# A change to a kernel

A Trainium2 kernel in raw Bass. Each change is traced through the code before it is run; then its result is given, and at the end why.

## The inputs

From the reference program:

~~~python
kernel_name = 'mk_decoder_preln_d2_seqx_r4_e1f229'
~~~

The reference program's inputs, by name, type and shape:

~~~text
x: float32 [8, 512, 256]
ctx_1024: float32 [8, 64, 256]
mask_Bx1xSxS2_bk1: bool [8, 1, 512, 64]
L0_attn_w_q: float32 [256, 1024]
L0_attn_w_k: float32 [256, 1024]
L0_attn_w_v: float32 [256, 1024]
L0_attn_w_proj: float32 [1024, 256]
L0_attn_b_proj: float32 [256]
L0_attn_ln_gamma: float32 [256]
L0_attn_ln_beta: float32 [256]
L0_xattn_Wq: float32 [256, 256]
L0_xattn_bq: float32 [256]
L0_xattn_Wk: float32 [256, 256]
L0_xattn_bk: float32 [256]
L0_xattn_Wv: float32 [256, 256]
L0_xattn_bv: float32 [256]
L0_ffn_W1: float32 [8, 1024, 256]
L0_ffn_b1: float32 [8, 1024]
L0_ffn_W2: float32 [8, 256, 1024]
L0_ffn_b2: float32 [8, 256]
L1_attn_gate_norm_w: float32 [256]
L1_attn_gate_in_norm_w: float32 [256]
L1_attn_gate_w: float32 [8, 256]
L1_attn_gp_norm_w: float32 [8, 256]
L1_attn_gp_w: float32 [8, 1024, 256]
L1_attn_dp_norm_w: float32 [8, 512]
L1_attn_dp_w: float32 [8, 256, 512]
L1_xattn_Wq: float32 [256, 256]
L1_xattn_bq: float32 [256]
L1_xattn_Wk: float32 [256, 256]
L1_xattn_bk: float32 [256]
L1_xattn_Wv: float32 [256, 256]
L1_xattn_bv: float32 [256]
L1_xattn_Wo: float32 [256, 256]
L1_xattn_bo: float32 [256]
L1_ffn_w1: float32 [1024, 256]
L1_ffn_b1: float32 [1024]
L1_ffn_w2: float32 [256, 1024]
L1_ffn_b2: float32 [256]
~~~

## The kernel

This version passes the check below. Parts that the changes do not touch are left out, as marked.

~~~python
from contextlib import ExitStack
import numpy as np
import concourse.bass as bass
from concourse import mybir
F32 = mybir.dt.float32
F16 = mybir.dt.float16
BF16 = mybir.dt.bfloat16
I32 = mybir.dt.int32
U32 = mybir.dt.uint32
U8 = mybir.dt.uint8
ALU = mybir.AluOpType
ACT = mybir.ActivationFunctionType
# ... lines 13 to 17 left out
B, S, D = 8, 512, 256
# ... lines 19 to 141 left out
def self_attention(core, x, w_q, w_k, w_v, w_proj, b_proj, gamma, beta):
# ... lines 143 to 152 left out
    with ExitStack() as ctx:
# ... lines 154 to 212 left out
        VALUES = {1: (1, 0), 3: (1, 1), 5: (1, 2), 7: (1, 3), 12: (0, 0), 13: (0, 1), 14: (0, 2), 15: (0, 3)}
# ... lines 214 to 216 left out
        in_order = []
        for h in range(H):
            in_order.append(("qk", h))
            if h == TURN_ROWS:
                in_order += [("rows", c) for c in range(DC)]
            in_order.append(("proj", h) if h % 2 == 0 else ("turn", h))
            if h in VALUES:
                in_order.append(("v", VALUES[h]))
        bank_of = {job: n % 2 for n, job in enumerate(in_order)}
        st_bank = lambda n: ST + (1 if n == H * KT - 1 else n % 3)
        st_free = {H * KT - 1: 2, 1: 2}
        with nc.Block() as block:
# ... lines 229 to 267 left out
            def _(pe):
# ... lines 269 to 308 left out
                def rows(c, pair):
                    s = c % 2
                    if pair == 0:
# ... lines 312 to 315 left out
                    for j in (2 * pair, 2 * pair + 1):
# ... lines 317 to 411 left out
                for pair, (half, t) in enumerate(FIRST_V):
                    rows(0, pair)
# ... lines 414 to 525 left out
            def _(dve):
# ... lines 527 to 555 left out
                def row_max(c, pair):
                    dve.wait_ge(row_full, 1)
                    dve.sem_inc(row_full, -1)
                    nc.vector.tensor_reduce(top[:, c % 2, 2 * pair:2 * pair + 2], ps[:, ROW:ROW + 2, :], AX.X,
                                            ALU.max).then_inc(row_taken, 1)
                    if pair % 2:
# ... lines 562 to 707 left out
                for pair, (half, t) in enumerate(FIRST_V):
                    row_max(0, pair)
# ... lines 710 to 815 left out
        self.core, self.bank = core, bank
# ... lines 817 to 841 left out
    def turn_chunk(self, c, bank=None):
        nc, ps, bank = self.core.nc, self.core.ps, self.bank if bank is None else bank
# ... lines 844 to 850 left out
    def chunk_out(self, act, c, bank=None):
# ... lines 852 to 855 left out
class GateRows:
    E, K = 8, 2
    SEQUENCES = (3, B - 3)
# ... lines 859 to 864 left out
        E, K, T = self.E, self.K, self.ROOM_T
# ... lines 866 to 872 left out
        self.probs, self.hot, self.before = (sb(n, [P, T, E]) for n in ("probs", "hot", "before"))
# ... lines 874 to 955 left out
    def slots(self, dve, h, bank, bank_free=None):
        nc, ps, E, n = self.core.nc, self.core.ps, self.E, self.TILES[h]
        N = n * E
        place, before, hot, sums = (x[:, 0:n] for x in (self.place, self.before, self.hot, self.sums))
        dve.wait_ge(self.counts_full, 1)
        dve.sem_inc(self.counts_full, -1)
        upto_count = ps[:, bank, 0:N].rearrange("p (t e) -> p t e", e=E)
        tile_count = ps[:, bank, N:2 * N].rearrange("p (t e) -> p t e", e=E)
        for e in range(E):
            nc.vector.tensor_tensor_scan(before[:, :, e], self.ones_col[:, 0:n], tile_count[:, :, e], 0.0, ALU.mult, ALU.add)
        dve.drain()
        nc.vector.tensor_tensor(self.carry[:, h + 1, :], self.carry[:, h, :], before[:, n - 1, :], ALU.add)
        dve.drain()
        nc.vector.tensor_tensor(before, before, tile_count, ALU.subtract)
        dve.drain()
        last = nc.vector.tensor_tensor(place, before, upto_count, ALU.add)
        if bank_free is not None:
            last.then_inc(bank_free, 1)
        dve.drain()
        nc.vector.tensor_tensor(place, place, self.each(self.carry[:, h, :], n), ALU.add)
        dve.drain()
        nc.vector.tensor_scalar(hot, place, float(self.ROOM), None, ALU.is_le)
        nc.vector.tensor_scalar(place, place, -1.0, None, ALU.add)
        dve.drain()
        nc.vector.tensor_tensor(place, place, self.each(self.base[:], n), ALU.add)
        dve.drain()
        nc.vector.tensor_tensor(place, place, hot, ALU.mult)
        dve.drain()
        for i in range(self.K):
            nc.vector.tensor_tensor(self.kept[i][:, 0:n], self.kept[i][:, 0:n], place, ALU.mult)
            dve.drain()
            nc.vector.tensor_reduce(sums, self.kept[i][:, 0:n], AX.X, ALU.add)
            dve.drain()
            nc.vector.tensor_scalar(self.slot[:, i, self.tiles(h)], sums, float(self.ROWS), None, ALU.add)
            dve.drain()
        dve.drain().then_inc(self.slots_made, 1)
# ... lines 992 to 1000 left out
def middle(core, gate, context, w_q, b_q, w_k, b_k, w_v, b_v, w_1, b_1, w_2, b_2, gate_norm, gate_in_norm, gate_w):
# ... lines 1002 to 1006 left out
    BANKS, EARLY = 8, 6
    E = gate.E
    VALUES, ROOTS, QUANTISE, GATES = 1, 2, 3, 4
    GATE_STEPS = GATES
    EARLY_PARTS = len(gate.SEQUENCES) - 1
    CHOICE = [sum(gate.SEQUENCES[:h + 1]) - 1 + GATES for h in range(EARLY_PARTS)]
    ps16 = lambda i: ps[:, i, :].bitcast(BF16)
    with ExitStack() as ctx:
# ... lines 1015 to 1051 left out
        g_v, g_a = sbg("v", [P, TT, D]), sbg("a", [P, 2, TT, D])
        g_r, g_rT = sbg("r", [P, TT, D], BF16), sbg("rT", [P, TT, DC, P], BF16)
        g_junk = sbg("junk", [P, TT * D], BF16)
        ones = sbg("ones", [P, P])
        gw, gw_below = sbg("gw", [E, D]), sbg("gw_below", [E, D])
        gw_sum, gw_mean = sbg("gw_sum", [P, 1]), sbg("gw_mean", [P, 1])
        half_up, half_down = sbg("half_up", [P, 1]), sbg("half_down", [P, 1])
        gwT = sbg("gwT", [P, DC, E], BF16)
        up, minus_up = sbg("up", [P, 1]), sbg("minus_up", [P, 1])
        semg = lambda name: core.sem(f"gate_{name}", ctx)
        gate_loaded = core.sem("gate_loaded")
        gw_part, gw_total, gw_round, gw_turned = (semg(n) for n in ("gw_part", "gw_total", "gw_round", "gw_turned"))
        v_ready, squared, per_made, u_made, zeros_made = (semg(n) for n in ("v_ready", "squared", "per_made", "u_made", "zeros_made"))
        r_made, r_turned, r_out, gates_full = (semg(n) for n in ("r_made", "r_turned", "r_out", "gates_full"))
        a_used = semg("a_used")
        loaded, b_loaded = lasting("loaded"), lasting("b_loaded")
        w_loaded, w_used, b1_used = [sem("w_loaded0"), sem("w_loaded1")], sem("w_used"), sem("b1_used")
        over = AcrossMax(core, ctx, "c_over", 3, 6, 7)
        free = [sem(f"free{i}") for i in range(BANKS)]
        w_round, v_made = sem("w_round"), sem("v_made")
        pre_full, pre_out, v_full, cols_full, cols_out = (
            sem(n) for n in ("pre_full", "pre_out", "v_full", "cols_full", "cols_out"))
        normed, rows_made, rows_turned, rows_out = (sem(n) for n in ("normed", "rows_made", "rows_turned", "rows_out"))
        sc_full, less_top, exp_pe, exp_dve = (sem(n) for n in ("sc_full", "less_top", "exp_pe", "exp_dve"))
        pT_full, pT_out, av_full = sem("pT_full"), sem("pT_out"), sem("av_full")
        f_normed, f_made, f_turned, f_out = (sem(n) for n in ("f_normed", "f_made", "f_turned", "f_out"))
        w2T_full, w2T_out, b1_set = sem("w2T_full"), sem("w2T_out"), sem("b1_set")
        pair_full, pair_out, wT_full, wT_out = (sem(n) for n in ("pair_full", "pair_out", "wT_full", "wT_out"))
        outT_full, outT_out, back_full = sem("outT_full"), sem("outT_out"), sem("back_full")
        early = ["c0", "c1", "cols", "gw", "wq", "k0", "k1"] + [f"v{i}" for i in range(B // 2)] + ["wk0", "wk1", "bk", "gwT"]
        early += ["rows00", "rows01", "scores0", "rows10", "rows11"]
        early_bank = {job: n % EARLY for n, job in enumerate(early)}
        in_order = []
        for b in range(B + GATE_STEPS):
            if b < B:
                in_order += [("pT", b), ("w2T", b, 0), ("w2T", b, 1)]
            if 1 <= b <= B:
                in_order += [("f_rows", b - 1, 0), ("f_rows", b - 1, 1)]
            if b + 1 < B:
                in_order += [("scores", b + 1)]
            if b < B:
                in_order += [("w2T", b, 2), ("w2T", b, 3), ("av", b, 0), ("av", b, 1)]
            if 0 <= b - GATES < B:
# ... lines 1095 to 1104 stand in the diff
                in_order += [("pair", b, 1)]
            if b + 2 < B:
                in_order += [("rows", b + 2, 0), ("rows", b + 2, 1)]
            if b < B:
                in_order += [("wT", b)]
            if 0 <= b - QUANTISE < B:
                in_order += [("gate_rows", b - QUANTISE)]
        bank_of = {job: n % BANKS for n, job in enumerate(in_order)}
        with nc.Block() as block:
            @block.sync
            def _(sp):
                sp.dma_start(c_rows[:], context.rearrange("b s d -> (b s) d").rearrange("(t p) d -> p t d", p=P)).then_inc(loaded, 16)
                for i, src in enumerate((w_q, w_k, w_v)):
                    sp.dma_start(w[:, i], src.rearrange("(c p) n -> p c n", p=P)).then_inc(loaded, 16)
                for dst, src in ((bq_col, b_q), (bk_col, b_k)):
                    for c in range(DC):
                        sp.dma_start(dst[:, c:c + 1], src[c * P:(c + 1) * P].unsqueeze(1)).then_inc(loaded, 16)
                sp.dma_start(bv_row[:], row_of(b_v)).then_inc(loaded, 16)
                sp.dma_start(gw[:], gate_w).then_inc(gate_loaded, 16)
                sp.dma_start(norm1[:], row_of(gate_norm)).then_inc(gate_loaded, 16)
                sp.dma_start(norm2[:], row_of(gate_in_norm)).then_inc(gate_loaded, 16)
                sp.dma_start(b1_rows[:], b_1.rearrange("g (c p) -> (g c) p", p=P)).then_inc(b_loaded, 16)
                sp.dma_start(b2_rows[:], b_2.rearrange("g (c p) -> (g c) p", p=P)).then_inc(b_loaded, 16)
                for g in range(B):
                    if g >= 2:
                        sp.wait_ge(w_used, 1)
                        sp.sem_inc(w_used, -1)
                    sp.dma_start(w2[:, g % 2], w_2[g].rearrange("(c p) o -> p c o", p=P)).then_inc(w_loaded[g % 2], 16)
                    sp.dma_start(w1[:, g % 2, :, 0:D], w_1[g].rearrange("(c p) h -> p c h", p=P)).then_inc(w_loaded[g % 2], 16)
                    if g == 1:
                        zeros = outT[:].rearrange("p c s -> p (c s)")
                        sp.wait_ge(zeros_made, 1)
                        sp.sem_inc(zeros_made, -1)
                        for e in range(E):
                            sp.dma_start(gate.inbox[e * gate.ROOM:(e + 1) * gate.ROOM, :].rearrange("(p t) d -> p (t d)", p=P),
                                         zeros).then_inc(gate.zeroed, 16)
                        sp.dma_start(gate.outbox[gate.ROWS:gate.ROWS + 1, :], zeros[0:1, 0:D]).then_inc(gate.zeroed, 16)
                sp.wait_ge(w_used, 2)
                sp.sem_inc(w_used, -2)
                sp.wait_ge(loaded, 16 * 9)
                sp.wait_ge(b_loaded, 16 * 2)
                sp.wait_ge(gate_loaded, 16 * 3)
            @block.gpsimd
# ... lines 1148 to 1165 left out
            def _(pe):
                def take(bank):
                    pe.wait_ge(free[bank], 1)
                    pe.sem_inc(free[bank], -1)
# ... lines 1170 to 1228 left out
                def pair(g, m):
                    bank = bank_of["pair", g, m]
                    if m == 0:
                        pe.wait_ge(w2T_out, 4)
                        pe.sem_inc(w2T_out, -4)
                        pe.wait_ge(b1_set, 1)
                        pe.sem_inc(b1_set, -1)
                    take(bank)
                    for c in range(FC):
                        last = nc.tensor.matmul(ps[:, bank, 0:D + 1], w2T[:, c, m * P:(m + 1) * P], w1[:, g % 2, c, :],
                                                start=(c == 0), stop=(c == FC - 1))
                    last.then_inc(pair_full, 1)
# ... lines 1241 to 1294 left out
                for bank in range(BANKS):
                    pe.sem_inc(free[bank], 1)
# ... lines 1297 to 1340 left out
                for m in range(DC):
                    take(early_bank[f"wk{m}"])
                    for c in range(DC):
                        last = nc.tensor.matmul(ps[:, early_bank[f"wk{m}"], :], wqT[:, c, m * P:(m + 1) * P], kT[:, c, :],
                                                start=(c == 0), stop=(c == DC - 1))
                    last.then_inc(pre_full, 1)
                take(early_bank["bk"])
                for c in range(DC):
                    last = nc.tensor.matmul(ps[0:1, early_bank["bk"], :], bq_col[:, c:c + 1], kT[:, c, :],
                                            start=(c == 0), stop=(c == DC - 1))
                last.then_inc(pre_full, 1)
                pe.wait_ge(gw_round, 1)
                pe.sem_inc(gw_round, -1)
                take(early_bank["gwT"])
                for c in range(DC):
                    last = nc.tensor.transpose(ps[:, early_bank["gwT"], c * E:(c + 1) * E], gw[:, c * P:(c + 1) * P], ident[0:E, 0:E])
                last.then_inc(gw_turned, 1)
                for c in range(DC):
                    rows(0, c, early_bank[f"rows0{c}"])
                pe.wait_ge(pre_out, DC + 1)
                pe.sem_inc(pre_out, -(DC + 1))
                scores(0, early_bank["scores0"])
                for c in range(DC):
                    rows(1, c, early_bank[f"rows1{c}"])
                pe.wait_ge(v_made, 1)
                pe.sem_inc(v_made, -1)
                for b in range(B + GATE_STEPS):
                    if b < B:
                        turn_weights(b)
                        turn_w2(b, 0)
                        turn_w2(b, 1)
                    if 1 <= b <= B:
                        for c in range(DC):
                            f_rows(b - 1, c)
                    if b + 1 < B:
                        scores(b + 1, bank_of["scores", b + 1])
                    if b < B:
                        turn_w2(b, 2)
                        turn_w2(b, 3)
                        values(b, 0)
                        values(b, 1)
                    if 0 <= b - GATES < B:
                        gates(b - GATES)
# ... lines 1384 to 1397 stand in the diff
                    if b < B:
                        pair(b, 1)
                    if b + 2 < B:
                        for c in range(DC):
                            rows(b + 2, c, bank_of["rows", b + 2, c])
                    if b < B:
                        turn_pair(b)
                    if 0 <= b - QUANTISE < B:
                        gate_rows(b - QUANTISE)
                for bank in range(BANKS):
                    take(bank)
            @block.scalar
            def _(act):
                def early_out(dst, src, job, column=None):
                    act.wait_ge(pre_full, 1)
                    act.sem_inc(pre_full, -1)
                    if column is None:
                        nc.scalar.activation(dst, src, ACT.Copy).then_inc(free[early_bank[job]], 1)
                    else:
                        nc.scalar.activation(dst, src, ACT.Identity, bias=column).then_inc(free[early_bank[job]], 1)
                    act.drain().then_inc(pre_out, 1)
                def normalise(b):
                    for t in range(TT):
                        n = b * TT + t
                        nc.scalar.activation(xn[:, t, :], X[:, n, :], ACT.Identity, scale=ln.rstd[:, n:n + 1], bias=shift[:, n:n + 1])
                    act.drain().then_inc(rows_made, 1)
                def f_normalise(b):
                    act.wait_ge(f_normed, 1)
                    act.sem_inc(f_normed, -1)
                    for t in range(TT):
                        nc.scalar.activation(f_xn[:, t, :], X[:, b * TT + t, :], ACT.Identity, scale=f_ln.rstd[:, t:t + 1],
                                             bias=f_shift[:, t:t + 1])
                    act.drain().then_inc(f_made, 1)
                def rows_turned_out(c, bank):
                    act.wait_ge(rows_turned, 1)
                    act.sem_inc(rows_turned, -1)
                    nc.scalar.activation(xnT[:, c, :], ps[:, bank, :], ACT.Copy).then_inc(free[bank], 1)
                    act.drain().then_inc(rows_out, 1)
                def f_rows_out(b, c):
                    bank = bank_of["f_rows", b, c]
                    act.wait_ge(f_turned, 1)
                    act.sem_inc(f_turned, -1)
                    nc.scalar.activation(f_xnT[:, c, :], ps[:, bank, :], ACT.Copy).then_inc(free[bank], 1)
# ... lines 1441 to 1449 left out
                def weights_out(b):
# ... lines 1451 to 1453 left out
                    nc.scalar.activation(probsT[:], ps[0:SK, bank, :], ACT.Copy).then_inc(free[bank], 1)
                    act.drain().then_inc(pT_out, 1)
                def w2_out(g, i):
# ... lines 1457 to 1459 left out
                    nc.scalar.activation(w2T[:, 2 * i:2 * i + 2, :].rearrange("p c h -> p (c h)"), ps[:, bank, :],
                                         ACT.Copy).then_inc(free[bank], 1)
                    act.drain().then_inc(w2T_out, 1)
                def pair_turned(g, m):
                    bank = bank_of["pair", g, m]
# ... lines 1465 to 1467 left out
                    nc.scalar.activation(bias[:, g % 2, m:m + 1], ps[:, bank, D:D + 1], ACT.Identity,
                                         bias=b2_col[:, g * DC + m:g * DC + m + 1]).then_inc(free[bank], 1)
# ... lines 1470 to 1473 left out
                def wT_turned(g):
# ... lines 1475 to 1477 left out
                    nc.scalar.activation(wT[:].rearrange("p c h -> p (c h)"), ps[:, bank, :], ACT.Copy).then_inc(free[bank], 1)
                    act.drain().then_inc(wT_out, 1)
                def outputs_out(b, m):
# ... lines 1481 to 1483 left out
                    nc.scalar.activation(outT[:, m, :], ps[:, bank, :], ACT.Identity, bias=bias[:, b % 2, m:m + 1]).then_inc(free[bank], 1)
                    act.drain().then_inc(outT_out, 1)
                def experts_rows(b):
                    for t in range(TT):
                        n = b * TT + t
                        nc.scalar.activation(gate.u[:, n, :], X[:, n, :], ACT.Identity, scale=u_factor[:, b % 2, t:t + 1],
                                             bias=u_shift[:, b % 2, t:t + 1])
                    act.drain().then_inc(u_made, 1)
# ... lines 1492 to 1500 left out
                    a = g_a[:, b % 2]
                    for t in range(TT):
                        nc.scalar.activation(a[:, t, :], a[:, t, :], ACT.Identity, scale=per[:, b % 2, t:t + 1], bias=up[:])
                    act.drain()
                    nc.scalar.activation(g_r[:].rearrange("p t d -> p (t d)"), a.rearrange("p t d -> p (t d)"), ACT.Identity,
                                         bias=minus_up[:])
                    act.drain().then_inc(r_made, 1)
                    act.drain().then_inc(a_used, 1)
                def gate_rows_out(b):
                    bank = bank_of["gate_rows", b]
                    act.wait_ge(r_turned, 1)
                    act.sem_inc(r_turned, -1)
                    nc.scalar.activation(g_rT[:].rearrange("p t c q -> p (t c q)"), ps16(bank), ACT.Copy).then_inc(free[bank], 1)
                    act.drain().then_inc(r_out, 1)
                act.wait_ge(loaded, 16 * 9)
                for c in range(DC):
                    early_out(cT[:, c, :], ps[:, early_bank[f"c{c}"], :], f"c{c}")
                act.wait_ge(cols_full, 1)
                act.sem_inc(cols_full, -1)
                cols = early_bank["cols"]
                nc.scalar.activation(b1_col[:], ps[:, cols, 0:B * FC], ACT.Copy)
                nc.scalar.activation(b2_col[:], ps[:, cols, B * FC:B * (FC + DC)], ACT.Copy).then_inc(free[cols], 1)
                act.drain().then_inc(cols_out, 1)
                early_out(wqT[:].rearrange("p c n -> p (c n)"), ps[:, early_bank["wq"], :], "wq")
                for m in range(DC):
                    early_out(kT[:, m, :], ps[:, early_bank[f"k{m}"], :], f"k{m}", bk_col[:, m:m + 1])
                for m in range(DC):
                    early_out(wk_all[:, m, :], ps[:, early_bank[f"wk{m}"], :], f"wk{m}")
                early_out(bk_row[:], ps[0:1, early_bank["bk"], :], "bk")
                act.wait_ge(normed, 1)
                act.sem_inc(normed, -1)
                normalise(0)
                for c in range(DC):
                    rows_turned_out(c, early_bank[f"rows0{c}"])
                normalise(1)
                powers(0)
                for c in range(DC):
                    rows_turned_out(c, early_bank[f"rows1{c}"])
                normalise(2)
                for b in range(B + GATE_STEPS):
                    if b < B:
                        weights_out(b)
                        w2_out(b, 0)
                        w2_out(b, 1)
# ... lines 1545 to 1550 stand in the diff
                    if b + 1 < B:
                        powers(b + 1)
                    if b == B:
                        square(b - ROOTS)
                    if b == 1:
                        act.wait_ge(gate.zeroed, 16 * (E + 1))
# ... lines 1557 to 1562 stand in the diff
                        square(b - ROOTS)
                    if 0 <= b - QUANTISE < B:
                        quantise(b - QUANTISE)
                    if 0 <= b - ROOTS and b < B:
                        square(b - ROOTS)
                    if b < B:
                        pair_turned(b, 1)
# ... lines 1570 to 1577 stand in the diff
                    if 0 <= b - QUANTISE < B:
# ... lines 1579 to 1585 stand in the diff
            @block.vector
            def _(dve):
                def statistics(b):
                    for n in range(b * TT, (b + 1) * TT):
                        nc.vector.bn_stats(ln.stats[:, n, :], X[:, n, :])
                def less_maximum(bank):
                    dve.wait_ge(sc_full, 1)
                    dve.sem_inc(sc_full, -1)
                    rows = ps[:, bank, 0:TT * SK].rearrange("p (t k) -> p t k", k=SK)
                    nc.vector.tensor_reduce(top[:], rows, AX.X, ALU.max)
                    dve.drain()
                    nc.vector.tensor_tensor(probs[:], rows, top[:].unsqueeze(2).broadcast_to([P, TT, SK]),
                                            ALU.subtract).then_inc(free[bank], 1)
                    dve.drain().then_inc(less_top, 1)
                def seed(value, half, tmp, root):
                    nc.vector.tensor_scalar(tmp.bitcast(I32), value.bitcast(I32), 1, None, ALU.arith_shift_right)
                    nc.vector.tensor_scalar(half, value, -0.5, None, ALU.mult)
                    dve.drain()
                    nc.vector.tensor_scalar(root.bitcast(I32), tmp.bitcast(I32), -1.0, RSQRT_SEED, ALU.mult, ALU.add)
                    dve.drain()
                def newton(root, half, tmp):
                    for _ in range(3):
                        nc.vector.tensor_tensor(tmp, root, root, ALU.mult)
                        dve.drain()
                        nc.vector.tensor_tensor(tmp, tmp, half, ALU.mult)
                        dve.drain()
                        nc.vector.scalar_tensor_tensor(out=root, in0=tmp, scalar=1.5, in1=root, op0=ALU.add, op1=ALU.mult)
                        dve.drain()
                def gate_values(b):
                    dve.drain()
                    for n in range(b * TT, (b + 1) * TT):
                        nc.vector.bn_aggr(mean_var[:, n, :], core.row_stats[:, n, :])
                    dve.drain()
                    for t in range(TT):
                        n = b * TT + t
                        nc.vector.scalar_tensor_tensor(out=g_v[:, t, :], in0=X[:, n, :], scalar=mean_var[:, n, 0:1], in1=norm1[:],
                                                       op0=ALU.subtract, op1=ALU.mult)
                    dve.drain().then_inc(v_ready, 1)
                    if b >= 2:
                        dve.wait_ge(a_used, 1)
                        dve.sem_inc(a_used, -1)
                    nc.vector.tensor_tensor(g_a[:, b % 2], g_v[:], norm2[:].unsqueeze(1).broadcast_to([P, TT, D]), ALU.mult)
                    dve.drain()
                    nc.vector.tensor_reduce(g_peak[:, b % 2, :], g_a[:, b % 2], AX.X, ALU.max, apply_absolute_value=True)
# ... lines 1630 to 1669 left out
                def gate_logits(b):
# ... lines 1671 to 1673 left out
                    nc.vector.scalar_tensor_tensor(out=gate.logits[:, seq, :], in0=ps[:, bank, 0:TT * E].rearrange("p (t e) -> p t e", e=E),
                                                   scalar=gw_mean[:], in1=g_step[:, seq].unsqueeze(2).broadcast_to([P, TT, E]),
                                                   op0=ALU.mult, op1=ALU.mult).then_inc(free[bank], 1)
                def add_values(b):
# ... lines 1678 to 1681 left out
                    for i in range(2):
# ... lines 1683 to 1690 left out
                        last.then_inc(free[bank], 1)
# ... lines 1692 to 1698 left out
                def add_outputs(b):
                    for i in range(2):
# ... lines 1701 to 1704 left out
                        nc.vector.tensor_tensor(seq, ps[:, bank, :].rearrange("p (j d) -> p j d", d=D), seq,
                                                ALU.add).then_inc(free[bank], 1)
# ... lines 1707 to 1730 left out
                    nc.vector.tensor_scalar(w[:, i], w[:, i], per_step[:, i:i + 1], ROUND, ALU.mult, ALU.add)
                dve.drain()
                for i in range(3):
                    nc.vector.tensor_scalar(w[:, i], w[:, i], -ROUND, step[:, i:i + 1], ALU.add, ALU.mult)
                dve.drain().then_inc(w_round, 1)
                dve.wait_ge(gw_total, 1)
                dve.sem_inc(gw_total, -1)
                nc.vector.tensor_scalar(gw_mean[:], ps[:, early_bank["gw"], 0:1], 1.0 / (E * D), 1e-5, ALU.mult, ALU.max).then_inc(free[early_bank["gw"]], 1)
                dve.drain()
                nc.vector.tensor_scalar(half_up[:], gw_mean[:], 0.5, None, ALU.mult)
                nc.vector.tensor_scalar(half_down[:], gw_mean[:], -0.5, None, ALU.mult)
                dve.drain()
                nc.vector.tensor_scalar(gw_below[:], gw[:], half_down[0:E, :], None, ALU.is_lt)
                dve.drain()
                nc.vector.scalar_tensor_tensor(out=gw[:], in0=gw[:], scalar=half_up[0:E, :], in1=gw_below[:],
                                               op0=ALU.is_gt, op1=ALU.subtract).then_inc(gw_round, 1)
                for b in range(4, B):
                    statistics(b)
                dve.drain()
                for n in range(NT):
                    nc.vector.bn_aggr(ln.mean_var[:, n, :], ln.stats[:, n, :])
                dve.drain()
                ln.inverse_root(dve)
                nc.vector.scalar_tensor_tensor(out=shift[:], in0=ln.mean_var[:, :, 0], scalar=-1.0, in1=ln.rstd[:],
                                               op0=ALU.mult, op1=ALU.mult)
                dve.drain().then_inc(normed, 1)
                for i in range(B // 2):
                    bank = early_bank[f"v{i}"]
                    dve.wait_ge(v_full, 1)
                    dve.sem_inc(v_full, -1)
                    nc.vector.tensor_tensor(v[:, 2 * i:2 * i + 2, :], ps[0:SK, bank, :].rearrange("p (j d) -> p j d", d=D),
                                            bv_row[0:SK, :].unsqueeze(1).broadcast_to([SK, 2, D]), ALU.add).then_inc(free[bank], 1)
                dve.drain().then_inc(v_made, 1)
                dve.wait_ge(gw_turned, 1)
                dve.sem_inc(gw_turned, -1)
                nc.vector.tensor_copy(gwT[:].rearrange("p c e -> p (c e)"), ps[:, early_bank["gwT"], 0:DC * E]).then_inc(free[early_bank["gwT"]], 1)
                gate.numbers(dve)
                less_maximum(early_bank["scores0"])
                for b in range(B + GATE_STEPS):
                    if b + 1 < B:
                        less_maximum(bank_of["scores", b + 1])
                    if b < B:
                        add_values(b)
# ... lines 1774 to 1779 stand in the diff
                        add_outputs(b - 1)
                    if 0 <= b - GATES < B:
                        gate_logits(b - GATES)
                    if b in CHOICE:
                        gate.less_maximum(dve, CHOICE.index(b))
                    if 0 <= b - ROOTS and b < B:
# ... lines 1786 to 1794 stand in the diff
    def __init__(self, core, ctx):
        self.core = core
        self.K = 2
        self.ROWS = NT * P
        self.outbox = core.nc.dram_tensor("expert_out", (self.ROWS + 1, D), F32, kind="Internal").ap()
        self.slot = core.sb("m_slot", [P, self.K, NT + 2 * TT], U32, ctx)
        self.share = core.sb("m_share", [P, self.K, NT + 2 * TT], F32, ctx)
    def prepare(self, ctx):
        self.got = self.core.sb("b_got", [P, self.K, TT, D], F32, ctx)
        self.slot_now = self.core.sb("b_slot_now", [P, self.K, TT], U32, ctx)
        self.fetched = [[self.core.sem(f"b_fetched{i}{t}") for t in range(TT)] for i in range(self.K)]
        self.used = self.core.sem("b_used", ctx)
    def choose(self, pool, b, first=False):
        if not first:
            pool.wait_ge(self.used, self.K * TT)
            pool.sem_inc(self.used, -(self.K * TT))
        self.core.nc.gpsimd.tensor_copy(self.slot_now[:], self.slot[:, :, bass.ds(b * TT, TT)])
        pool.drain()
    def fetch(self, pool, choices):
        for i in choices:
            for t in range(TT):
                self.core.nc.gpsimd.indirect_dma_start(
                    out=self.got[:, i, t, :], out_offset=None, in_=self.outbox,
                    in_offset=bass.IndirectOffsetOnAxis(ap=self.slot_now[:, i, t:t + 1], axis=0),
                    bounds_check=self.ROWS, oob_is_err=False).then_inc(self.fetched[i][t], 16)
    def add(self, dve, b, choices=range(2)):
        for i in choices:
            for t in range(TT):
                row = self.core.X[:, b * TT + t, :]
                dve.wait_ge(self.fetched[i][t], b * 16 + 16)
                self.core.nc.vector.scalar_tensor_tensor(
                    out=row, in0=self.got[:, i, t, :], scalar=self.share[:, i, bass.ds(b * TT + t, 1)], in1=row,
                    op0=ALU.mult, op1=ALU.add).then_inc(self.used, 1)
            dve.drain()
    def leave(self, dve):
        for t in range(TT):
            for i in range(self.K):
                dve.wait_ge(self.fetched[i][t], 16 * (B + 2))
def experts(core, routes, gate, up_norm, up_w, down_norm, down_w):
    nc, X, ps, ident, ident16 = core.nc, core.X, core.ps, core.ident, core.ident16
    E, I, K = 8, 512, 2
    ROOM = min(int(I * 1.5), NT * P // E)
    ROWS = E * ROOM
    assert ROOM == gate.ROOM
# ... lines 1839 to 1844 left out
    with ExitStack() as outer:
# ... lines 1846 to 1854 left out
        with ExitStack() as ctx:
# ... lines 1856 to 1859 left out
            BUFFERS = 3
            W_UP, W_ALL = OC * D, OC * D + DC * I
            stage = [sb(f"stage{j}", [P, W_ALL]) for j in range(BUFFERS)]
# ... lines 1863 to 1865 left out
            w_sum, half_w, minus_half_w = sb("w_sum", [P, BUFFERS, 2]), sb("half_w", [P, 2]), sb("minus_half_w", [P, 2])
            ones = sb("ones", [P, P])
            w_loaded, w_used = [sem(f"w_loaded{j}") for j in range(BUFFERS)], sem("w_used")
            w_part, w_total, w_round, w_turned, w_out, w3_used = (
                sem(n) for n in ("w_part", "w_total", "w_round", "w_turned", "w_out", "w3_used"))
            REST, COUNTS, TURNED = len(gate.SEQUENCES) - 1, 7, 4
            with nc.Block() as block:
                @block.sync
                def _(sp):
                    for e in range(E):
                        j = e % BUFFERS
                        if e >= BUFFERS:
                            sp.wait_ge(w_used, 1)
                            sp.sem_inc(w_used, -1)
                        sp.dma_start(up[j], up_w[e].rearrange("(c p) h -> p c h", p=P)).then_inc(w_loaded[j], 16)
                        sp.dma_start(down[j], down_w[e].rearrange("(c p) i -> p c i", p=P)).then_inc(w_loaded[j], 16)
                    sp.dma_start(up_n[:], row_of(up_norm)).then_inc(up_loaded, 16)
                    sp.wait_ge(gate.sent, 16 * K * NT)
                    for e in range(2):
                        load(sp, e, e)
                    sp.wait_ge(w_used, BUFFERS)
                    sp.sem_inc(w_used, -BUFFERS)
                @block.gpsimd
                def _(pool):
                    for part in range(1, REST + 1):
                        gate.send(pool, part)
                    pool.wait_ge(gate.sent, 16 * K * NT)
                @block.scalar
                def _(act):
                    gate.power(act, REST)
                    def magnitudes(e):
                        j = e % BUFFERS
                        act.wait_ge(w_loaded[j], 32)
                        act.sem_inc(w_loaded[j], -32)
                        for i, w in enumerate((up[j], down[j])):
                            flat = w.rearrange("p c n -> p (c n)")
                            nc.scalar.activation(junk[:, 0:flat.shape[1]], flat, ACT.Abs, accum_out=w_sum[:, j, i:i + 1])
                            act.drain()
                        act.drain().then_inc(w_part, 1)
                    def turned_out(e):
                        for i in range(3):
                            act.wait_ge(w_turned, 1)
                            act.sem_inc(w_turned, -1)
                            dst = upT[:, e, i, :] if i < DC else downT[:, e].rearrange("p c n -> p (c n)")
                            nc.scalar.activation(dst, ps16(TURNED + i), ACT.Copy).then_inc(w_out, 1)
                    for e in range(BUFFERS):
# ... lines 1912 to 1919 stand in the diff
                        pe.wait_ge(w_part, 1)
                        pe.sem_inc(w_part, -1)
                        nc.tensor.matmul(ps[:, e % BUFFERS, 0:2], ones[:], w_sum[:, e % BUFFERS, :], start=True, stop=True).then_inc(w_total, 1)
                    def turn(e):
                        pe.wait_ge(w_round, 1)
                        pe.sem_inc(w_round, -1)
                        if e:
                            pe.wait_ge(w_out, 3)
                            pe.sem_inc(w_out, -3)
                        for m in range(DC):
                            for c in range(OC):
                                last = nc.tensor.transpose(ps16(TURNED + m)[:, c * P:(c + 1) * P],
                                                           w3[:, c * D + m * P:c * D + (m + 1) * P], ident16[:])
                            last.then_inc(w_turned, 1)
                        for c in range(IC):
                            for m in range(DC):
                                at = OC * D + m * I + c * P
                                last = nc.tensor.transpose(ps16(TURNED + DC)[:, c * D + m * P:c * D + (m + 1) * P], w3[:, at:at + P], ident16[:])
                        last.then_inc(w_turned, 1)
                        pe.drain().then_inc(w3_used, 1)
                    pe.wait_ge(gate.kept_made, 1)
                    pe.sem_inc(gate.kept_made, -1)
                    gate.count(pe, REST, COUNTS)
                    for e in range(BUFFERS):
# ... lines 1944 to 1951 stand in the diff
                def _(dve):
                    nc.vector.memset(ones[:], 1.0)
                    gate.less_maximum(dve, REST)
                    gate.choose(dve, REST)
                    gate.slots(dve, REST, COUNTS)
                    for e in range(E):
                        j = e % BUFFERS
                        dve.wait_ge(w_total, 1)
                        dve.sem_inc(w_total, -1)
                        mean = w_mean[:, e, :]
                        for i, n in enumerate((O * D, D * I)):
                            nc.vector.tensor_scalar(mean[:, i:i + 1], ps[:, j, i:i + 1], 1.0 / n, 1e-5, ALU.mult, ALU.max)
                        dve.drain()
                        nc.vector.tensor_scalar(half_w[:], mean, 0.5, None, ALU.mult)
                        nc.vector.tensor_scalar(minus_half_w[:], mean, -0.5, None, ALU.mult)
                        dve.drain()
                        parts = ((0, up[j], slice(0, W_UP)), (1, down[j], slice(W_UP, W_ALL)))
                        flat = lambda w: w.rearrange("p c n -> p (c n)")
                        for i, w, part in parts:
                            nc.vector.tensor_scalar(below[:, part], flat(w), minus_half_w[:, i:i + 1], None, ALU.is_lt)
                        dve.drain()
                        if e:
                            dve.wait_ge(w3_used, 1)
                            dve.sem_inc(w3_used, -1)
                        for i, w, part in parts:
                            nc.vector.scalar_tensor_tensor(out=w3[:, part], in0=flat(w), scalar=half_w[:, i:i + 1], in1=below[:, part],
                                                           op0=ALU.is_gt, op1=ALU.subtract)
                        dve.drain().then_inc(w_round, 1)
                        dve.drain().then_inc(w_used, 1)
                    dve.wait_ge(w3_used, 1)
                    dve.sem_inc(w3_used, -1)
        with ExitStack() as ctx:
            sb = lambda name, shape, dt=F32: core.sb(f"e_{name}", shape, dt, ctx)
            sem = lambda name: core.sem(f"e_{name}", ctx)
            lasting = lambda name: core.sem(f"e_{name}")
            down_n = sb("down_n", [P, E, I])
            junk = sb("junk", [P, 2 * I], BF16)
            value, half, tmp, rstd, peak, per_step = (sb(n, [P, RT]) for n in ("value", "half", "tmp", "rstd", "peak", "per_step"))
            h_peak = sb("h_peak", [P, RT])
            h_squares, step, h_step = sb("h_squares", [P, RT]), sb("step", [P, 2, RT]), sb("h_step", [P, 2, RT])
            minus_round = sb("minus_round", [P, 1])
            per_row = sb("per_row", [P, 2, RT])
            a, r, rT = sb("a", [P, 2, RT, D]), sb("r", [P, RT, D], BF16), sb("rT", [P, RT, DC, P], BF16)
# ... lines 1995 to 2007 left out
            with nc.Block() as block:
# ... lines 2009 to 2053 left out
                def _(act):
# ... lines 2055 to 2115 left out
                    with act.Fori(0, E // 2 - 2) as pair:
# ... lines 2117 to 2188 left out
                def _(dve):
# ... lines 2190 to 2252 left out
                    with dve.Fori(0, E // 2 - 1) as pair:
                        for j in range(2):
                            expert(pair * 2 + j, j, last=False)
# ... lines 2256 to 3085 left out
~~~

## The check

Each version is built for the chip and then run in the instruction-level simulator with its race detector on. The run must end, and the outputs must be finite and agree with the reference within bounds. A version can fail by a data race, a semaphore race, a deadlock, NaN or inf, wrong values, a read of memory that it has not written, or a refusal by the build. The simulator fills memory that was never written with NaN and refuses most reads of bytes that still belong to an earlier tile.

## Change 1, to the kernel above

~~~diff
--- before.py
+++ after.py
@@ -1095,10 +1095,10 @@
                 in_order += [("gates", b - GATES)]
             if 1 <= b <= B:
                 in_order += [("outT", b - 1, 0), ("outT", b - 1, 1)]
+            if b < B:
+                in_order += [("pair", b, 0)]
             if b - 1 in CHOICE:
                 in_order += [("counts", CHOICE.index(b - 1))]
-            if b < B:
-                in_order += [("pair", b, 0)]
             if 1 <= b <= B:
                 in_order += [("back", b - 1, 0), ("back", b - 1, 1)]
             if b < B:
@@ -1384,14 +1384,14 @@
                     if 1 <= b <= B:
                         for m in range(DC):
                             outputs(b - 1, m)
+                    if b < B:
+                        pair(b, 0)
                     if b - 1 in CHOICE:
                         part = CHOICE.index(b - 1)
                         pe.wait_ge(gate.kept_made, 1)
                         pe.sem_inc(gate.kept_made, -1)
                         take(bank_of["counts", part])
                         gate.count(pe, part, bank_of["counts", part])
-                    if b < B:
-                        pair(b, 0)
                     if 1 <= b <= B:
                         turn_back(b - 1, 0)
                         turn_back(b - 1, 1)
@@ -1545,6 +1545,8 @@
                     if 1 <= b <= B:
                         for c in range(DC):
                             f_rows_out(b - 1, c)
+                    if b == B:
+                        experts_rows(B - 1 - QUANTISE)
                     if b < B:
                         w2_out(b, 2)
                         w2_out(b, 3)
@@ -1557,6 +1559,8 @@
                     if 1 <= b <= B:
                         for m in range(DC):
                             outputs_out(b - 1, m)
+                    if b == B - 1:
+                        f_normalise(b)
                     if b < B:
                         pair_turned(b, 0)
                     if b > B and b - ROOTS < B:
@@ -1570,8 +1574,9 @@
                     if b + 2 < B:
                         for c in range(DC):
                             rows_turned_out(c, bank_of["rows", b + 2, c])
+                    if b < B - 1:
+                        f_normalise(b)
                     if b < B:
-                        f_normalise(b)
                         wT_turned(b)
                     if b + 3 < B:
                         normalise(b + 3)
@@ -1579,7 +1584,7 @@
                         gate_rows_out(b - QUANTISE)
                     if b in CHOICE[1:]:
                         gate.power(act, CHOICE.index(b))
-                    if 0 <= b - QUANTISE < B:
+                    if 0 <= b - QUANTISE < B and b != B - 1:
                         experts_rows(b - QUANTISE)
                     if b == CHOICE[0]:
                         gate.power(act, 0)
@@ -1774,6 +1779,8 @@
                         f_statistics(b)
                     if b - 1 in CHOICE:
                         gate.choose(dve, CHOICE.index(b - 1))
+                        bank = bank_of["counts", CHOICE.index(b - 1)]
+                        gate.slots(dve, CHOICE.index(b - 1), bank, free[bank])
                     if b >= B and b - ROOTS < B:
                         gate_roots(b - ROOTS)
                     if 1 <= b <= B:
@@ -1786,9 +1793,6 @@
                         gate_roots(b - ROOTS)
                     if 0 <= b - VALUES < B:
                         gate_values(b - VALUES)
-                    if b - 1 in CHOICE:
-                        bank = bank_of["counts", CHOICE.index(b - 1)]
-                        gate.slots(dve, CHOICE.index(b - 1), bank, free[bank])
                 dve.wait_ge(a_used, 2)
                 dve.sem_inc(a_used, -2)
 class Routes:
@@ -1912,8 +1916,8 @@
                         magnitudes(e)
                     for e in range(E):
                         turned_out(e)
-                        if e + BUFFERS < E:
-                            magnitudes(e + BUFFERS)
+                        if 1 <= e and e - 1 + BUFFERS < E:
+                            magnitudes(e - 1 + BUFFERS)
                 @block.tensor
                 def _(pe):
                     def total(e):
@@ -1944,8 +1948,8 @@
                         total(e)
                     for e in range(E):
                         turn(e)
-                        if e + BUFFERS < E:
-                            total(e + BUFFERS)
+                        if 1 <= e and e - 1 + BUFFERS < E:
+                            total(e - 1 + BUFFERS)
                     pe.wait_ge(w_out, 3)
                     pe.sem_inc(w_out, -3)
                 @block.vector
~~~

### Trace

1. The hunks, in order.
- `in_order`: `("pair", b, 0)` moves ahead of `("counts", ...)`, changing the banks of those two jobs.
- PE loop: `pair(b, 0)` moves ahead of the `kept_made` wait and `gate.count`.
- ACT: new `experts_rows(B - 1 - QUANTISE)` at b == 8; touches `u_factor`, `u_shift`, `gate.u`, `u_made`.
- ACT: `f_normalise(7)` moves ahead of `pair_turned(7, 0)`; touches `f_normed`, `f_xn`, `f_made`.
- ACT: the old `f_normalise` site is limited to b < 7, and the old `experts_rows` site skips b == 7.
- DVE: `gate.slots` moves from the end of the iteration to just after `gate.choose`.
- `experts`: ACT `magnitudes` and PE `total` for expert 3 onward each shift by one expert.

2. Constants. `SEQUENCES = (3, 5)`, so `EARLY_PARTS` = 1 and `CHOICE = [3 - 1 + 4] = [6]`. The condition `b - 1 in CHOICE` holds only at b = 7, and `CHOICE[1:]` is empty.

3. Bank order at b = 7. Jobs, numbered from the start of the iteration: 0 pT, 1-2 w2T 0/1, 3-4 f_rows(6), 5-6 w2T 2/3, 7-8 av, 9 gates(3), 10-11 outT(6), 12 pair 0, 13 counts, 14-15 back(6), 16 pair 1, 17 wT, 18 gate_rows(4). The PE loop issues this same order. Every bank is looked up by job name, so both sides follow the swap.

4. Does any `take` up to counts need a release that DVE gives only after `slots`? Job 13 reuses job 5's bank, released by ACT in `w2_out(7, 2)`. Job 12 reuses job 4's, released in `f_rows_out(6, 1)`. Jobs 9, 10 and 11 reuse banks of 1, 2 and 3, all released by ACT. Job 8 reuses pT, job 7 reuses gate_rows(3), job 6 reuses wT(6) and job 5 reuses pair(6,1), again all ACT. Jobs 3 and 4 reuse back(5), released by `add_outputs(5)` in DVE's iteration 6. None waits on a later DVE action.

5. DVE now blocks at `dve.wait_ge(self.counts_full, 1)` before `add_outputs(6)`, `gate_logits(3)`, `gate_roots(5)` and `gate_values(6)`. What does PE need before count? `pair(7, 0)` waits `w2T_out` 4, which ACT gives, and `b1_set` 1, whose producer is left out. Could that producer sit behind `slots`? In the starting order PE runs `pair(7, 0)` before `turn_back(6, ...)`, while DVE needs `back_full` in `add_outputs(6)`. A `b1_set` given after that DVE point would already deadlock. A producer on Pool waiting for `slots_made` first would also deadlock, since the old slots came after `add_outputs(6)`. So `b1_set` for g = 7 precedes both.

6. After count, back(6,0) reuses w2T3 and back(6,1) reuses av0, already released by `add_values(7)`. Job 17 reuses gates(3), released by `gate_logits(3)`, which DVE reaches once back(6) is full; PE issues back before job 17. At b = 8 gates(4) is job 21 and reuses counts' bank, released inside `slots`. No cycle.

7. Data of the moved `slots`. `choose` makes `kept` and signals `kept_made`; PE counts, then `counts_full` lets `slots` start. `hot` and `kept` are rewritten only after that wait. The removed interval held only routines for other sequences, and `gate.power(act, 0)` ran in iteration 6. Pool's send may start earlier, but rows of sequences 0..2 were made by ACT iteration 5 and zeroing was awaited by ACT at b == 1. Pool's own lines are left out.

8. Can ACT hang at the earlier `f_normalise(7)`? `f_normed` follows `f_statistics(7)`, which DVE reaches before `choose`. It needs `av_full`, hence `weights_out(7)`, which is ahead on ACT. DVE iteration 6 needs `square(4)` and `quantise(3)`, done in ACT iteration 6. It closes.

9. Is `f_xn` still being read? `f_rows_out(6, 0)` and `(6, 1)` have waited on `f_turned`, so PE has finished both transposes of sequence 6. PE consumed the previous `f_made` before those transposes. Sequence 7's `add_outputs` writes X only after back(7), which depends on this normalisation. Each b still gets exactly one `f_normalise`.

10. `experts_rows(4)` now reads `u_factor[:, 0]` at b = 8, and `gate_roots(6)` in DVE iteration 8 targets the same parity. What keeps the write behind the read? ACT issues `square(6)` at `if b == B: square(b - ROOTS)`, after `experts_rows(4)` and its `act.drain().then_inc(u_made, 1)`. The body of `gate_roots` is left out, but its natural gate is `squared`.

11. Could the write precede the `squared` wait, or sit in `gate_values`? Before the change, `experts_rows(4)` ended ACT iteration 7, and `gate_roots(6)` opened DVE iteration 8. The nearby ACT waits, `a_used` from `quantise(4)` among them, precede that read. A write ahead of `squared` would already have raced in the checked version, and so would a write in `gate_values(6)`. The ordering therefore comes from `square(6)`, which still follows the moved read. `gate_roots(5)` uses parity 1.

12. The order of `u_made` increments stays 0, 1, ..., 7: 4 in iteration 8 before 5 at its end. X of sequence 4 was last written by `add_outputs(4)` at b = 5.

13. Expert weights. ACT: magnitudes 0, 1, 2, turned_out(0), turned_out(1), magnitudes(3), ..., turned_out(5), magnitudes(7). PE: totals 0..2, turn(0), turn(1), total(3), ..., turn(5), total(7). All eight occur once and the two conditions match.

14. Does DVE e = 3 starve? It needs total(3), after turn(1), which needs `w_round` of e = 1 and `w_out` 3 from turned_out(0). DVE e = 2 needs `w3_used` of turn(1). Magnitudes(3) needs the load released by `w_used` of e = 0. Each is available. At the end total(7) follows turn(5), and DVE e = 7 waits on it after round 6; load 7 needs DVE e = 4.

15. Reuse there: total(e + 2) writes bank (e - 1) % 3 after `w_round(e)`, so DVE's reads of that bank are finished; DVE may be reading bank (e + 1) % 3, another bank. The PSUM page of the Trainium skill asks for separation by bank and quadrant, which holds. `w_sum` is rewritten after its earlier total signalled `w_total`, through DVE and turn.

16. No new operand form appears. The riskiest new access is `experts_rows(4)` reading `u_factor[:, 0]` in iteration 8; it is closed by `if b == B: square(b - ROOTS)` standing after it. The remaining doubt lies in left-out bodies. The forecast is that the version passes.

Verdict before the run: it passes the check (chance of passing: 88 in 100).

### Result

The version passed the check. It also gave the right result on a Trainium2 chip.

## Why change 1 passed

A near version deadlocked:

~~~text
DeadlockException: Deadlock detected!
simulate(): machine quiescent with 5 timeline(s) still parked — deadlock:
  Core 0: ACT waits for PE, PE waits for ACT.
  The program has branches, so an instruction said to be still to come may never run.
  Core 0: ACT is stuck at I-25914 (EventSemaphore, just before kernel.py:1914): g_w_turned (Sem242) is 0 and must be >= 1. PE I-26067 (Matmult, kernel.py:1935) would add 1, but comes 11 instructions after I-26054, where PE is stuck; 20 more instructions would add to it.
[cut]
~~~

From that version to this one:

~~~diff
--- before.py
+++ after.py
@@ -1949,6 +1949,6 @@
                     for e in range(E):
                         turn(e)
-                        if e + BUFFERS < E:
-                            total(e + BUFFERS)
+                        if 1 <= e and e - 1 + BUFFERS < E:
+                            total(e - 1 + BUFFERS)
                     pe.wait_ge(w_out, 3)
                     pe.sem_inc(w_out, -3)
~~~

The easiest place to break was expert-weight preparation, where `total` on PE must shift once `magnitudes` on ACT does. ACT now runs `turned_out(e)`, then `magnitudes(e - 1 + BUFFERS)` from e = 1, so expert 3's `w_part` arrives only after `turned_out(1)`. PE matches: `if 1 <= e and e - 1 + BUFFERS < E:` puts `total(3)` after `turn(1)`. So `turn(1)` supplies `w_turned`, ACT drains it and makes `magnitudes(3)`, and `total(3)` finds `w_part`.

The near version kept `total(e + BUFFERS)` on PE. After `turn(0)`, `total(3)` waited for `w_part`, while ACT in `turned_out(1)` waited for the `w_turned` of the not yet issued `turn(1)`. The message shows ACT waiting on `g_w_turned` at 0, its producer 11 instructions after I-26054, where PE is stuck. I-26054 is likely the `w_part` wait; the visible text does not name its semaphore. The count fits: I-26067 plus "20 more" is 21 increments, three per turn for experts 1 to 7. The rule comes from the code: a producer must not stand behind a wait that depends on it.

The other moves also close: bank lookups go by job name, `free[bank]` gates reuse, and `square(6)` still follows the moved `experts_rows(4)`.

The trace in hindsight. Steps 13 and 14 decided the case: magnitudes(3) after turned_out(1) on ACT, total(3) after turn(1) on PE, and all eight experts once on each. The trace ranked the `experts_rows` move as riskiest; the near version failed at the expert pairing, which the trace had closed separately. Steps 5, 7, 10 and 11 leaned on left-out bodies: the producer of `b1_set`, Pool's lines, and `gate_roots`. The pass settles in the simulator that the moved `slots` causes no deadlock and that the race detector finds nothing in the `u_factor` reuse. The chip run shows a right result there, without proving those orderings.

To carry over. When a software-pipelined step is delayed by an iteration on one engine, write out both engines' in-order sequences and check that each wait's producer does not stand behind a wait that needs the consumer's later work. Here `total` had to shift together with `magnitudes`.
